# A change to a kernel

A Trainium2 kernel in raw Bass for eight cores. Each change is traced through the code before it is run; then its result is given, and at the end why.

## The inputs

From the reference program:

~~~python
kernel_name = 'mk_xattn_ffn_d2_seqx_r8_2c94a7'
~~~

The reference program's inputs, by name, type and shape, before any split over the cores:

~~~text
x: float32 [32, 128, 128]
ctx_1024: float32 [32, 128, 128]
L0_xattn_Wq: float32 [128, 128]
L0_xattn_bq: float32 [128]
L0_xattn_Wk: float32 [128, 128]
L0_xattn_bk: float32 [128]
L0_xattn_Wv: float32 [128, 128]
L0_xattn_bv: float32 [128]
L0_xattn_Wo: float32 [128, 128]
L0_xattn_bo: float32 [128]
L0_ffn_clip_x: float32 [1]
L0_ffn_clip_down: float32 [1]
L0_ffn_w_gate: float32 [352, 128]
L0_ffn_w_up: float32 [352, 128]
L0_ffn_w_down: float32 [128, 352]
L1_xattn_Wq: float32 [128, 128]
L1_xattn_Wk: float32 [128, 128]
L1_xattn_Wv: float32 [128, 128]
L1_xattn_bv: float32 [128]
L1_xattn_Wo: float32 [128, 128]
L1_xattn_bo: float32 [128]
L1_ffn_gate_w: float32 [16, 128]
L1_ffn_expert_bias: float32 [16]
L1_ffn_w1: float32 [16, 128, 128]
L1_ffn_w2: float32 [16, 128, 128]
L1_ffn_w3: float32 [16, 128, 128]
L1_ffn_sw1: float32 [128, 128]
L1_ffn_sw2: float32 [128, 128]
L1_ffn_sw3: float32 [128, 128]
~~~

## The kernel

This version passes the check below. Parts that the changes do not touch are left out, as marked.

~~~python
from contextlib import ExitStack, contextmanager
import concourse.bass as bass
from concourse import mybir
F32 = mybir.dt.float32
F16 = mybir.dt.float16
BF16 = mybir.dt.bfloat16
ALU = mybir.AluOpType
ACT = mybir.ActivationFunctionType
AX = mybir.AxisListType
P = 128
B = 32
S = 128
D = 128
H = 16
DK = D // H
HG = 4
NG = H // HG
CB = 4
CT = CB * S
# ... lines 20 to 22 left out
OB = B // CORES
# ... lines 24 to 27 left out
E = 16
TOPK = 4
R = HG * DK
# ... lines 31 to 39 left out
PACKED = P + 8 * D + 6 + HG
# ... lines 41 to 51 left out
def build(nc, x, ctxT, w, consts, outT):
    ds = bass.ds
    with ExitStack() as top:
        def sb(name, shape, dt=F32):
            return top.enter_context(nc.sbuf_tensor(name, shape, dt))
        def sem(name):
            return top.enter_context(nc.semaphore(name))
# ... lines 59 to 74 left out
        head_mask = columns[:, 6:6 + HG]
        packedb = sb("packedb", [P, P + 2 * HG * P], BF16)
        identb = packedb[:, 0:P]
        maskS, maskT = packedb[:, P:P + HG * P], packedb[:, P + HG * P:]
# ... lines 79 to 82 left out
        HL = sb("HL", [P, 2, 4, CT], F16)
        KD = sb("KD", [P, 2, HG, CT], F16)
        QDW = sb("QDW", [P, 2, NG * HG * CT // 2])
        QD = [QDW[:, u, :].bitcast(F16).rearrange("p (g h t) -> p g h t", g=NG, h=HG) for u in range(2)]
# ... lines 87 to 90 left out
        EXPERTS = E + 1
        n_w = EXPERTS * D
        w_hi, w_lo = (sb(f"experts_{part}", [P, 3 * n_w], F16) for part in ("hi", "lo"))
        SEL = sb("SEL", [2 * E, E, P], F16)
        GW = sb("GW", [P, E])
        EB = sb("EB", [P, E])
        sel_col = sb("sel_col", [2 * E, E])
        PS = top.enter_context(nc.psum_tensor("PS", [P, 8 * 512], F32))
        bank = [PS[:, n * 512:(n + 1) * 512] for n in range(8)]
        def chunk_root(dve, moments, b, step):
# ... lines 101 to 103 left out
            nc.vector.tensor_tensor(NWS[:, :], RSTD[:, :], RSTD[:, :], ALU.mult).then_inc(step, 1)
            dve.wait_ge(step, 3)
            nc.vector.tensor_tensor(NWS[:, :], NWS[:, :], VAR[:, :], ALU.mult).then_inc(step, 1)
            dve.wait_ge(step, 4)
            nc.vector.tensor_scalar(NWS[:, :], NWS[:, :], -0.5, 1.5, ALU.mult, ALU.add).then_inc(step, 1)
            dve.wait_ge(step, 5)
            nc.vector.tensor_tensor(RSTD[:, :], NWS[:, :], RSTD[:, :], ALU.mult).then_inc(step, 1)
# ... lines 111 to 114 left out
        q_hi, q_lo, k_hi, k_lo = range(4)
        RING_V = 3
        V_SLOT1 = NC % RING_V
        def k_stores(scratch, u):
            rows = scratch.rearrange("(m n d) t -> m d n t", n=3, d=DK)
            return [(rows[:, :, n, :], HL[:, u, part, :]) for n, part in ((0, k_hi), (2, k_hi), (1, k_lo))]
        def q_stores(scratch, u):
            rows = scratch.rearrange("(m n d) t -> m d n t", n=3, d=DK)
            return [(rows[:, :, n, :], HL[:, u, part, :]) for n, part in ((0, q_hi), (1, q_hi), (2, q_lo))]
        def k_loads(scratch, u):
            return [(KP[u][0:MROW, :, :], scratch.rearrange("(g r) t -> r g t", g=NG))]
        def q_loads(scratch, u):
            rows = scratch.rearrange("(g h r) t -> h r g t", g=NG, h=HG)
            step = MROW // HG
            return [(QD[u][step * h:step * (h + 1), :, h, :], rows[h]) for h in range(HG)]
        K_PIECE, V_PIECE, XT_PIECE, Q_PIECE = range(4)
# ... lines 131 to 133 left out
        def layer(L):
# ... lines 135 to 137 left out
            chunks = nb // CB
            TL = 3 if first else OB
            if first:
                PIECES = [(4 * c + p - (5 if c else 9), c, p) for c in range(chunks) for p in range(4)]
                PIECES += [(4 * chunks + p - 5, chunks, p) for p in (K_PIECE, V_PIECE)]
            else:
                PIECES = [(-2, 0, XT_PIECE), (-1, 0, Q_PIECE)]
            order = {(c, p): n for n, (_, c, p) in enumerate(PIECES)}
# ... lines 146 to 148 left out
            LOWS = [(c, p) for _, c, p in PIECES if p in (K_PIECE, Q_PIECE)]
            low_order = {cp: n for n, cp in enumerate(LOWS)}
# ... lines 151 to 154 left out
            LAST = nb + TL + 3
            def max_bank(b, half):
                if not first and (b, half) == (nb - 1, 1):
                    return 4
                return 2 * half if b < TL else 0
            def piece_bank(c, p):
                if first and (c, p) == (1, V_PIECE):
                    return bank[6]
                return bank[(0, 1, 6, 5)[p]] if first and c == 0 else bank[5]
            def q_slot(c):
                return c % 2
            def v_slot(c):
                return c % RING_V if first else V_SLOT1
            with ExitStack() as own:
                def osb(name, shape, dt=F32):
                    return own.enter_context(nc.sbuf_tensor(f"{name}{L}", shape, dt))
                XN = osb("XN", [P, 2, CB, D])
                XNT = osb("XNT", [P, 2, CT])
                PT = osb("PT", [P, 2, NG, HG * S])
                OT = osb("OT", [P, 2, 2 * S])
                M = osb("M", [P, 2, H])
                MT = osb("MT", [H, 2, S], F16)
                REC = osb("REC", [P, 2, H])
                OQ = osb("OQ", [P, 2, D])
                OF = osb("OF", [P, 2, S])
# ... lines 180 to 191 stand in the diff
                stored_q = [sem(f"q_stored{u}_{t}") for u in range(2)]
                prob_in = [sem(f"probs_operands_loaded{u}_{t}") for u in range(2)]
                s_mm, maxed = sem(f"scores_ready_{t}"), sem(f"maxima_taken_{t}")
                m_turned, m_kept = sem(f"maxima_turned_{t}"), sem(f"maxima_kept_{t}")
                m_in = [sem(f"maxima_row_loaded{u}_{t}") for u in range(2)]
                st_mm, exped = sem(f"scores_T_ready_{t}"), sem(f"probs_ready_{t}")
                pv, ot_kept, turned = sem(f"pv_done_{t}"), sem(f"out_T_kept_{t}"), sem(f"out_turned_{t}")
                recd, normed = sem(f"denominators_inverted_{t}"), sem(f"out_normalised_{t}")
                of_turned, of_kept = sem(f"out_F_turned_{t}"), sem(f"out_F_kept_{t}")
                proj, added = sem(f"out_projected_{t}"), sem(f"residual_added_{t}")
                otz = sem(f"out_bank_zeroed_{t}")
                root = sem(f"own_root_{t}")
                NPROB = (1 if first else 0) + HG
                def wait(eng, semaphore, value):
                    if value > 0:
                        eng.wait_ge(semaphore, value)
                def alive(b):
                    return 0 <= b < nb
                def late(s):
                    return not first and s == nb
                with nc.Block() as block:
                    @block.sync
                    def _(sp):
                        def load_ctx(c):
                            if c >= 2:
                                sp.wait_ge(piece_mm, order[c - 2, V_PIECE] + 1)
                            col = c % NC
                            sp.dma_start(CX[:, c % 2, :], ctxT[:, col * CT:(col + 1) * CT]).then_inc(cx_in[c % 2], 16)
                        def store(c, piece, stores, done):
                            sp.wait_ge(kept, order[c, piece] + 1)
                            for n, (dst, src) in enumerate(stores):
                                if n == len(stores) - 1:
                                    sp.wait_ge(low, low_order[c, piece] + 1)
                                sp.dma_start(dst, src).then_inc(done, 16)
                        def store_k(c):
                            store(c, K_PIECE, k_stores(k_scratch[c % 2], q_slot(c)), stored_k[c % 2])
                        def store_q(c):
                            store(c, Q_PIECE, q_stores(q_scratch[c % 2], q_slot(c)), stored_q[c % 2])
                        def load_k(c):
                            u = q_slot(c)
# ... lines 232 to 238 left out
                        def load_q(c):
                            u = q_slot(c)
# ... lines 241 to 247 left out
                        def store_maxima(b):
                            u, tok = q_slot(b // CB), slice(b % CB * S, (b % CB + 1) * S)
# ... lines 250 to 258 left out
                        for s in range(START, LAST):
                            for c in range(chunks + first):
# ... lines 261 to 264 left out
                                if first and c < chunks:
# ... lines 266 to 274 left out
                            if alive(s - 1):
# ... lines 276 to 279 left out
                        if first:
                            load_k(chunks)
                            u = q_slot(chunks)
                            sp.wait_ge(prob_in[u], 16 * (NPROB * (chunks // 2) + 1))
                    @block.gpsimd
                    def _(pool):
# ... lines 286 to 290 left out
                        def normalise(which, moments, aggregated, c, out, done):
# ... lines 292 to 294 left out
                            v, r = NWT[:, which, 0, :], NWT[:, which, 1, :]
                            pool.wait_ge(aggregated, (c + 1) * CB)
                            link(nc.gpsimd.tensor_tensor(v, var, CONST[:, 0, :], ALU.add))
                            link(nc.gpsimd.tensor_tensor(r, v, CONST[:, 1, :], ALU.pow))
                            link(nc.gpsimd.tensor_tensor(v, v, r, ALU.mult))
                            link(nc.gpsimd.tensor_tensor(v, v, r, ALU.mult))
                            link(nc.gpsimd.tensor_tensor(v, v, CONST[:, 1, :], ALU.mult))
                            link(nc.gpsimd.tensor_tensor(v, v, CONST[:, 2, :], ALU.add))
                            link(nc.gpsimd.tensor_tensor(r, r, v, ALU.mult))
                            link(nc.gpsimd.tensor_tensor(out, X[:, b, :], mean.unsqueeze(2).to_broadcast(full), ALU.subtract))
                            nc.gpsimd.tensor_tensor(out, out, r.unsqueeze(2).to_broadcast(full), ALU.mult).then_inc(done, 1)
                        def normalise_in(c):
                            if c >= 2:
                                pool.wait_ge(piece_mm, order[c - 2, XT_PIECE] + 1)
                            pool.wait_ge(xn0, c)
                            normalise(0, MV0, agg0, c, XN[:, c % 2], xn0)
                        def normalise_out(c):
                            normalise(1, MV1, agg1, c, XOWN[:, :, :] if c == 0 else X[:, c * CB:(c + 1) * CB, :], xn1)
                        def add_bias(c):
                            if first and c == 0:
                                pool.wait_ge(biases_made, 1)
                            pool.wait_ge(xn0, c + 1 if first else OB)
# ... lines 317 to 336 stand in the diff
                                if s == -3:
                                    nc.gpsimd.memset(QDW[:, 1, :], 0.0).then_inc(zeroed[1], 1)
                                for c in range(chunks):
                                    if c > 0 and s == 4 * c - 8:
                                        normalise_in(c)
                                    if s == 4 * c - 2:
# ... lines 343 to 357 stand in the diff
                            n = order[c, p]
                            u = q_slot(c)
                            out = piece_bank(c, p)
                            if not first or n >= 4 and (c, p) != (1, V_PIECE):
                                wait(pe, kept, n)
                                wait(pe, low, sum(order[cp] < n for cp in LOWS))
                            if first and (c, p) == (1, V_PIECE):
                                pe.wait_ge(kept, order[0, XT_PIECE] + 1)
                            if p == XT_PIECE:
                                for j in range(CB):
                                    pe.wait_ge(xn0, c + 1 if first else j + 1)
                                    ins = nc.tensor.transpose(out[:, j * S:(j + 1) * S], XN[:, u, j, :], identf)
                            weights = 1 if not first or c == chunks else 0
                            if p == K_PIECE:
                                pe.wait_ge(cx_in[u], 16 * (c // 2 + 1))
                                ins = nc.tensor.matmul(out[:, :], WK[:, weights, :], CX[:, u, :], start=True, stop=True)
                            if p == V_PIECE:
                                for j in range(CB):
                                    ins = nc.tensor.matmul(out[:, j * D:(j + 1) * D], CX[:, u, j * S:(j + 1) * S],
                                                           WV[:, weights, :], start=True, stop=True)
                            if p == Q_PIECE:
                                pe.wait_ge(kept, order[c, XT_PIECE] + 1)
                                ins = nc.tensor.matmul(out[:, :], WQ[:, weights, :], XNT[:, u, :], start=True, stop=True)
                            ins.then_inc(piece_mm, 1)
                        def scores(b, half):
                            c = b // CB
                            u, tok = q_slot(c), slice(b % CB * S, (b % CB + 1) * S)
                            at = max_bank(b, half)
                            if at < 4:
                                wait(pe, maxed, 2 * b + half - (1 if b < TL else 0))
                            else:
                                pe.wait_ge(kept, len(PIECES))
                                pe.wait_ge(low, len(LOWS))
                            for k in range(2):
                                if not first:
                                    nc.tensor.matmul(bank[at + k], identb, maskS, start=True, stop=False)
                            if half == 0 and b % CB == 0:
                                pe.wait_ge(kept, order[c, Q_PIECE] + 1)
                                if first:
                                    pe.wait_ge(spread, c + 1)
                            for k in range(2):
                                rows = slice(R * (2 * half + k), R * (2 * half + k + 1))
                                ins = nc.tensor.matmul(bank[at + k], HL[rows, u, q_hi, tok], KD[rows, u, :, tok],
                                                       start=first, stop=True, tile_position=(rows.start, 0))
                            ins.then_inc(s_mm, 1)
                        def scores_T(b, g):
                            c = b // CB
                            u, tok = q_slot(c), slice(b % CB * S, (b % CB + 1) * S)
                            if g == 0 and b == 0:
                                pe.wait_ge(maxed, 2 * TL if first else 2 * (nb - 1))
                            wait(pe, exped, b * NG + g - 1)
                            if not first:
                                nc.tensor.matmul(bank[2 + g % 2], identb, maskT, start=True, stop=False)
                            if g == 0:
                                if b % CB == 0:
                                    pe.wait_ge(prob_in[u], 16 * NPROB * (c // 2 + 1))
                                pe.wait_ge(m_in[b % 2], 16 * (b // 2 + 1))
                            nc.tensor.matmul(bank[2 + g % 2], KP[u][0:MROW + 1, g, tok], QD[u][0:MROW + 1, g, :, tok],
                                             start=first, stop=True).then_inc(st_mm, 1)
                        def turn_maxima(b):
                            pe.wait_ge(maxed, 2 * b + 2)
                            wait(pe, m_kept, b)
                            wait(pe, normed, b - TL)
                            if first and b == 0:
                                pe.wait_ge(kept, order[1, V_PIECE] + 1)
                            nc.tensor.transpose(bank[6][0:H, 0:S], M[:, b % 2, :], identf).then_inc(m_turned, 1)
                        def product_v(b):
# ... lines 425 to 427 left out
                            for half in range(2):
                                pe.wait_ge(exped, b * NG + 2 * half + 2)
                                for j in range(2):
                                    for c in range(HG):
                                        n = NP * half + 2 * c + j
                                        values = VR[:, v_slot(b // CB), b % CB].rearrange("p h v -> p (h v)")
                                        start = (n - j) * VS + j * VW
                                        ins = nc.tensor.matmul(bank[4][32 * c:32 * c + VS, half * S:(half + 1) * S],
                                                               values[:, start:start + VS],
                                                               PT[:, b % 2, n // HG, n % HG * S:(n % HG + 1) * S],
                                                               start=j == 0, stop=j == 1, tile_position=(0, 32 * c))
                                ins.then_inc(pv, 1)
                        def turn_out(b):
                            pe.wait_ge(ot_kept, b + 1)
                            wait(pe, m_kept, min(b + TL + 1, nb))
                            wait(pe, normed, b)
                            for half in range(2):
                                ins = nc.tensor.transpose(bank[6][:, half * S:(half + 1) * S],
                                                          OT[:, b % 2, half * S:(half + 1) * S], identf)
# ... lines 447 to 470 left out
                        for s in range(START, LAST):
                            t_, o = s - TL, s - TL - 1
                            if alive(s):
                                scores(s, 0)
                            if first and 0 <= s < TL:
                                warm(WARM_FILL)
                            if alive(t_):
                                scores_T(t_, 0)
                            if alive(o - 2):
                                project_out(o - 2)
                            if alive(t_):
                                scores_T(t_, 1)
                            if alive(s - 1) and not late(s):
                                turn_maxima(s - 1)
                            if alive(o):
                                product_v(o)
                            if alive(s):
                                scores(s, 1)
                            if alive(t_):
                                scores_T(t_, 2)
                            if first and 0 <= s < TL:
# ... lines 492 to 496 left out
                            if first and s == LAST - 1:
                                pe.wait_ge(maxed, 2 * nb)
                                pe.wait_ge(kept, len(PIECES))
                                pe.wait_ge(low, len(LOWS))
# ... lines 501 to 503 left out
                            if alive(t_):
                                scores_T(t_, 3)
                            if alive(o - 1):
                                turn_normed(o - 1)
                            if alive(o):
                                turn_out(o)
                    @block.scalar
                    def _(act):
                        def keep_piece(c, p):
                            u = q_slot(c)
                            weights = 1 if not first or c == chunks else 0
                            act.wait_ge(piece_mm, order[c, p] + 1)
# ... lines 516 to 518 left out
                            if p in (K_PIECE, Q_PIECE):
                                part, bias = (k_hi, 1) if p == K_PIECE else (q_hi, 0)
                                if first and c >= 2:
                                    if p == K_PIECE:
                                        act.wait_ge(stored_k[u], 48 * (c // 2))
                                        act.wait_ge(spread, c - 1)
                                    else:
                                        act.wait_ge(stored_q[u], 48 * (c // 2))
                                        act.wait_ge(s_mm, 2 * (c - 1) * CB)
                                ins = nc.scalar.activation(HL[:, u, part, :], src, ACT.Identity,
                                                           bias=bqk[:, weights, bias:bias + 1])
                            if p == V_PIECE:
# ... lines 531 to 534 left out
                                slot = V_SLOT1 if c == chunks else v_slot(c)
                                ins = nc.scalar.copy(VR[:, slot, :, :, 0:DK].rearrange("p b h d -> p (b h) d"),
                                                     src.rearrange("p (m d) -> p m d", d=DK))
                            ins.then_inc(kept, 1)
# ... lines 539 to 550 left out
                        def keep_out_F(b):
                            act.wait_ge(of_turned, b + 1)
                            wait(act, proj, b - 1)
                            nc.scalar.copy(OF[:, b % 2, :], bank[7][:, 0:S]).then_inc(of_kept, 1)
# ... lines 555 to 559 left out
                            act.wait_ge(const_made, 1)
                            nc.scalar.activation(SIG[:, 0:1], onesf[:, 0:1], ACT.Exp)
                        for s in range(START, LAST):
                            t_, o = s - TL, s - TL - 1
                            if first and s == -5:
                                nc.scalar.activation(QDW[:, 0, :], onesf[:, 0:1].to_broadcast([P, NG * HG * CT // 2]),
                                                     ACT.Copy, scale=0.0).then_inc(zeroed[0], 1)
                            if alive(t_):
                                probs(t_, 0)
                                probs(t_, 1)
                            if alive(s - 1) and not late(s):
                                keep_maxima(s - 1)
                            if alive(o):
                                keep_out_T(o)
                            if alive(t_):
                                probs(t_, 2)
                            if late(s):
                                keep_maxima(s - 1)
                            for c, p in at_step.get(s, []):
                                keep_piece(c, p)
                            if first and s == 2:
                                act.wait_ge(biases_mm, 1)
# ... lines 582 to 591 stand in the diff
                    def _(dve):
                        def stats_in(b):
                            if b % CB == 0:
                                dve.wait_ge(x_in[b // CB], 16)
                            nc.vector.bn_stats(STATS[:, 0, b, :], X[:, b, :]).then_inc(st0, 1)
                        def moments_in(b):
                            dve.wait_ge(st0, b + 1)
                            nc.vector.bn_aggr(MV0[:, b, :], STATS[:, 0, b, :]).then_inc(agg0, 1)
                        def make_low(c, p):
                            weights = 1 if not first or c == chunks else 0
                            u = q_slot(c)
                            part, bias = (k_hi, 1) if p == K_PIECE else (q_hi, 0)
# ... lines 604 to 618 stand in the diff
                            out = bank[6][:, 0:2 * S].rearrange("p (h v) -> p h v", v=HV)
                            nc.vector.reciprocal(REC[:, b % 2, :].unsqueeze(2), out[:, :, DK:DK + 1]).then_inc(recd, 1)
                            dve.wait_ge(recd, b + 1)
                            nc.vector.tensor_tensor(OQ[:, b % 2, :].rearrange("p (h d) -> p h d", d=DK), out[:, :, 0:DK],
                                                    REC[:, b % 2, :].unsqueeze(2).to_broadcast([P, H, DK]),
                                                    ALU.mult).then_inc(normed, 1)
                        def maxima(b, half):
                            if half == 0:
                                wait(dve, m_turned, b - 1)
                            dve.wait_ge(s_mm, 2 * b + half + 1)
                            at = 512 * max_bank(b, half)
                            nc.vector.tensor_reduce(M[:, b % 2, 2 * HG * half:2 * HG * (half + 1)],
                                                    PS[:, at:at + 1024].rearrange("p (h t) -> p h t", t=S),
                                                    AX.X, ALU.max).then_inc(maxed, 1)
                        def residual(b):
                            if b % CB == 0:
                                dve.wait_ge(biased, b // CB + 1)
                            dve.wait_ge(proj, b + 1)
                            nc.vector.tensor_tensor(X[:, b, :], bank[7][:, S:S + D], X[:, b, :], ALU.add).then_inc(added, 1)
                        def stats_out(b):
                            dve.wait_ge(added, b + 1)
                            nc.vector.bn_stats(STATS[:, 1, b, :], X[:, b, :]).then_inc(st1, 1)
# ... lines 641 to 649 left out
                        def normalise_own():
                            chunk_root(dve, MV0, 0, root)
                            for b in range(OB):
                                ins = nc.vector.tensor_scalar(XN[:, 0, b, :], X[:, b, :], MEAN[:, b:b + 1],
                                                              RSTD[:, b:b + 1], ALU.subtract, ALU.mult)
# ... lines 655 to 660 left out
                        for s in range(START, LAST):
                            o = s - TL - 1
                            if first and s == START + OB:
                                prepare_biases(dve)
                            if s == (START + OB if first else nb):
                                wait(dve, maxed, 0 if first else 2 * nb)
                                nc.vector.memset(bank[4][:, 0:2 * S], 0.0).then_inc(otz, 1)
                            if alive(o - 1):
                                normalise(o - 1)
                            if alive(s):
                                maxima(s, 0)
                            if alive(o - 2):
                                residual(o - 2)
                            for b in stats_step.get(s, []):
                                stats_in(b)
                            if alive(o - 2):
                                stats_out(o - 2)
                            if alive(s):
                                maxima(s, 1)
                            for b in stats_step.get(s, []):
                                moments_in(b)
                                if b == OB - 1:
                                    dve.wait_ge(agg0, OB)
# ... lines 684 to 692 stand in the diff
                            if first:
                                for weight_step in weight_steps[2 * max(s - WEIGHTS_FROM, 0):2 * max(s + 1 - WEIGHTS_FROM, 0)]:
                                    weight_step()
                                for c in range(chunks - 1):
                                    if s == 4 * c + CB + TL + 6:
                                        chunk_max(c)
                        if first:
                            for weight_step in weight_steps[2 * (LAST - WEIGHTS_FROM):]:
                                weight_step()
                            for c in range(chunks - 1):
                                if 4 * c + CB + TL + 6 >= LAST:
                                    chunk_max(c)
                            c = chunks - 1
                            dve.wait_ge(agg1, nb)
                            chunk_root(dve, MV1, c * CB, last_root)
                            dve.wait_ge(xn1, chunks - 1)
                            for b in range(c * CB, nb):
                                ins = nc.vector.tensor_scalar(X[:, b, :], X[:, b, :], MEAN[:, b - c * CB:b - c * CB + 1],
                                                              RSTD[:, b - c * CB:b - c * CB + 1], ALU.subtract, ALU.mult)
                            ins.then_inc(xn1, 1)
                            chunk_max(c)
        SIG = sb("SIG", [P, 2])
# ... lines 715 to 753 left out
        def prepare_biases(dve):
            dve.wait_ge(packed_in, 16 * len(packed_loads))
            for L in range(2):
                ins = nc.vector.tensor_scalar(BVW[:, L, :], identf, 0.0, bvc[:, L:L + 1], ALU.mult, ALU.add)
# ... lines 758 to 761 left out
        def prepare_biases(dve):
            dve.wait_ge(packed_in, 16 * len(packed_loads))
            for L in range(2):
                ins = nc.vector.tensor_scalar(BVW[:, L, :], identf, 0.0, bvc[:, L:L + 1], ALU.mult, ALU.add)
# ... lines 766 to 778 left out
        def ffn_weights_vector(dve):
# ... lines 780 to 791 left out
            def scales():
                linked()
                link(nc.vector.tensor_scalar(SW[:, :], SW[:, :], 1.0 / QMAX, None, ALU.mult))
# ... lines 795 to 797 left out
            def round_tiles(k):
                def stage():
                    linked()
                    for m in range(k * NI, (k + 1) * NI):
                        rows = WR[0:ROWS[m % NI], m, :]
                        ins = nc.vector.tensor_scalar(rows, rows, ISW[0:ROWS[m % NI], m:m + 1], MAGIC, ALU.mult, ALU.add)
                    link(ins)
                return stage
            def round_down():
                link(nc.vector.tensor_scalar(WDR[:, :], WDR[:, :], ISW[:, 2 * NI:], MAGIC, ALU.mult, ALU.add))
            def clip_tiles():
                linked()
                nc.vector.tensor_scalar(WR[:, :, :], WR[:, :, :], MAGIC, QMAX, ALU.subtract, ALU.min).then_inc(quantised, 1)
            def clip_down():
                nc.vector.tensor_scalar(WDR[:, :], WDR[:, :], MAGIC, QMAX, ALU.subtract, ALU.min).then_inc(quantised, 1)
            def diagonal():
                nc.vector.tensor_scalar(sd_diag[:, :], identf, SW[:, 2 * NI:], None, ALU.mult).then_inc(sd_made, 1)
            def select_columns():
                link(nc.vector.scalar_tensor_tensor(sel_col[:, :], identf[0:2 * E, E:2 * E], 1.0 / LOSCALE,
                                                    identf[0:2 * E, 0:E], ALU.mult, ALU.add))
            def select(part):
                def stage():
                    if part == 0:
                        linked()
                    e = slice(part * E // 2, (part + 1) * E // 2)
                    nc.vector.tensor_copy(SEL[:, e, :], sel_col[:, e].unsqueeze(2).to_broadcast([2 * E, E // 2, P]))
# ... lines 824 to 849 left out
        def ffn():
# ... lines 851 to 854 left out
            with ExitStack() as own:
                def osb(name, shape, dt=F32):
                    return own.enter_context(nc.sbuf_tensor(name, shape, dt))
                QX = osb("QX", [P, 2, CB, D])
                XQ = osb("XQ", [P, 2, CT], BF16)
                SL = osb("SL", [P, RING, CT])
                UL = osb("UL", [P, 2, CT])
                HS = osb("HS", [P, 2, NI, CT])
                HQ = osb("HQ", [P, NI, CT], BF16)
                YB = osb("YB", [P, OB, D])
                CM = osb("CM", [P, NI, NC])
                CMS, RS = osb("CMS", [P, NI]), osb("RS", [P, NI])
# ... lines 867 to 896 left out
                with nc.Block() as block:
                    @block.vector
                    def _(dve):
# ... lines 900 to 908 left out
                        def activation_scale(which, done):
                            link(nc.vector.tensor_scalar(SACT[:, which:which + 1], amax_bank[:, P:P + 1], SIG[:, which:which + 1],
                                                         1.0 / QMAX, ALU.mult, ALU.mult))
                            link(nc.vector.reciprocal(INV[:, which:which + 1], SACT[:, which:which + 1]))
                        def product(n, i):
# ... lines 914 to 916 left out
                            nc.vector.tensor_tensor(hidden_of(n)[:, i, :], up_bank[m % RING], SL[:, m % RING, :],
                                                    ALU.mult).then_inc(hid, 1)
# ... lines 919 to 932 left out
                        nc.vector.tensor_scalar(SWX[:, :], SW[:, 0:2 * NI], SACT[:, 0:1], None, ALU.mult).then_inc(x_scale, 1)
# ... lines 934 to 945 left out
                        link(nc.vector.tensor_tensor(CMS[:, :], CMS[:, :], SWX[:, NI:], ALU.mult))
# ... lines 947 to 950 left out
                        link(nc.vector.tensor_scalar(RS[:, :], SWX[:, NI:], INV[:, 1:2], None, ALU.mult))
# ... lines 952 to 954 left out
                        link(nc.vector.tensor_scalar(last, last, RS[0:rows, LAST_TILE:], MAGIC, ALU.mult, ALU.add))
                        link(nc.vector.tensor_scalar(last, last, MAGIC + QMAX, MAGIC - QMAX - 1.0, ALU.min, ALU.max))
                        nc.vector.tensor_scalar(HQ[0:rows, LAST_TILE, :], last, MAGIC, None, ALU.subtract).then_inc(h_last, 1)
# ... lines 958 to 963 left out
                        link(nc.vector.scalar_tensor_tensor(YB[:, :, :], out, SACT[:, 1:2],
                                                            SDB[:, :].unsqueeze(1).to_broadcast([P, OB, D]),
                                                            ALU.mult, ALU.mult))
# ... lines 967 to 974 left out
                    def _(pool):
# ... lines 976 to 980 left out
                        def product(n):
# ... lines 982 to 986 left out
                            nc.gpsimd.tensor_tensor(hidden_of(n)[0:rows, LAST_TILE, :], UL[0:rows, n % 2, :],
                                                    SL[0:rows, m % RING, :], ALU.mult).then_inc(hid_last, 1)
# ... lines 989 to 1074 left out
        W1, W3, W2 = ([part[:, n * n_w:(n + 1) * n_w].rearrange("p (e i) -> p e i", i=D) for part in (w_hi, w_lo)]
                      for n in range(3))
        def moe():
            TOK = OB * S
            EN = E + 1
            SHARED = E
            order = [SHARED] + list(range(E))
            AHEAD = 3
            RING = AHEAD + 2
            SLOTS = 4
            POOL_LOWS = EN - 2
            with ExitStack() as own:
                def osb(name, shape, dt=F32):
                    return own.enter_context(nc.sbuf_tensor(name, shape, dt))
                XN = osb("XNR", [P, OB, D])
                XT = osb("XTR", [P, TOK])
                XH, XL = osb("XHR", [P, TOK], F16), osb("XLR", [P, TOK], F16)
                T8 = osb("T8", [P, OB, 8])
                RAW, ABOVE, EQ, SC = (osb(n, [P, OB, E]) for n in ("RAW", "ABOVE", "EQ", "SC"))
                BI, CUT = osb("BI", [P, OB, E + TOPK]), osb("CUT", [P, OB, E + TOPK])
                CNT = osb("CNT", [P, OB])
                GH = osb("GH", [P, OB, E], F16)
                GP = osb("GP", [P, OB, 2 * E])
                GT = osb("GT", [2 * E, TOK], F16)
                SL = osb("SLE", [P, 2, TOK])
                HU = osb("HU", [P, RING, TOK])
                HE = osb("HE", [P, SLOTS, TOK])
                HH, HL = (osb(n, [P, SLOTS, TOK], F16) for n in ("HH", "HLE"))
                YT = osb("YT", [P, TOK])
# ... lines 1104 to 1106 left out
                gate_mm, up_mm, spread, down = sem("e_gate_mm"), sem("e_up_mm"), sem("gates_spread"), sem("e_down_mm")
# ... lines 1108 to 1111 left out
                full = [P, OB, E]
# ... lines 1113 to 1118 left out
                def make_low(engine, j):
                    return engine.tensor_tensor(HL[:, j % SLOTS, :], HE[:, j % SLOTS, :], HH[:, j % SLOTS, :], ALU.subtract)
                with nc.Block() as block:
                    @block.tensor
                    def _(pe):
                        def split_product(out, weights, e, hi, lo, first, last):
                            nc.tensor.matmul(out, weights[0][:, e, :], hi, start=first, stop=False, skip_group_check=True)
                            nc.tensor.matmul(out, weights[0][:, e, :], lo, start=False, stop=False, skip_group_check=True)
                            return nc.tensor.matmul(out, weights[1][:, e, :], hi, start=False, stop=last,
                                                    skip_group_check=True)
                        def gate_up(j):
                            k, e = j % 2, order[j]
# ... lines 1131 to 1136 left out
                        def spread_gates(j):
                            e = order[j]
# ... lines 1139 to 1144 left out
                            nc.tensor.matmul(gbanks[j % 2][:, :], SEL[:, e, :], GT[:, :],
                                             start=True, stop=True).then_inc(spread, 1)
                        def down_mm(j):
                            k = j % SLOTS
                            low_made(pe, j)
                            ins = split_product(ybank[:, :], W2, order[j], HH[:, k, :], HL[:, k, :], j == 0, j == EN - 1)
# ... lines 1151 to 1161 left out
                        for b in range(OB):
                            ins = nc.tensor.matmul(gbanks[0][:, b * E:(b + 1) * E], XT[:, b * S:(b + 1) * S], GW[:, :],
# ... lines 1164 to 1169 left out
                        for b in range(OB):
                            ins = nc.tensor.transpose(rbank[0:2 * E, b * S:(b + 1) * S], GP[:, b, :], identf)
# ... lines 1172 to 1184 left out
                    def _(act):
# ... lines 1186 to 1207 left out
                        nc.scalar.copy(GT[:, :], rbank[0:2 * E, :]).then_inc(g_kept, 1)
# ... lines 1209 to 1226 left out
                    def _(dve):
# ... lines 1228 to 1232 left out
                        def make_product(j):
# ... lines 1234 to 1237 left out
                            nc.vector.tensor_tensor(HU[:, j % RING, :], bank[2 + j % 2][:, :], SL[:, j % 2, :],
                                                    ALU.mult).then_inc(product, 1)
                        def gate(j):
# ... lines 1241 to 1243 left out
                            if order[j] == SHARED:
                                ins = nc.vector.tensor_copy(HE[:, j % SLOTS, :], HU[:, j % RING, :])
                            else:
                                dve.wait_ge(spread, j)
                                ins = nc.vector.tensor_tensor(HE[:, j % SLOTS, :], HU[:, j % RING, :],
                                                              gbanks[j % 2][:, :], ALU.mult)
                            ins.then_inc(hid, 1)
                        nc.vector.memset(BI[:, :, E:], -BIG)
                        chunk_root(dve, MV1, 0, root)
                        for b in range(OB):
                            nc.vector.tensor_scalar(XN[:, b, :], X[:, b, :], MEAN[:, b:b + 1], RSTD[:, b:b + 1],
                                                    ALU.subtract, ALU.mult).then_inc(xn, 1)
                        dve.wait_ge(x_hi, 1)
                        nc.vector.tensor_tensor(XL[:, :], rbank[:, :], XH[:, :], ALU.subtract).then_inc(x_lo, 1)
                        dve.wait_ge(logits, 1)
                        nc.vector.tensor_copy(RAW[:, :, :], gbanks[0][:, 0:OB * E])
                        link(nc.vector.tensor_tensor(BI[:, :, 0:E], gbanks[0][:, 0:OB * E].rearrange("p (b e) -> p b e", b=OB),
                                                     EB[:, :].unsqueeze(1).to_broadcast(full), ALU.add))
                        for b in range(OB):
                            ins = nc.vector.max(T8[:, b, :], BI[:, b, 0:E])
# ... lines 1264 to 1268 left out
                        link(nc.vector.tensor_tensor(ABOVE[:, :, :], CUT[:, :, 0:E], BI[:, :, 0:E], ALU.is_equal))
                        link(nc.vector.scalar_tensor_tensor(SC[:, :, :], ABOVE[:, :, :], -BIG, RAW[:, :, :],
                                                            ALU.mult, ALU.add))
                        link(nc.vector.tensor_reduce(CNT[:, :], SC[:, :, :], AX.X, ALU.max))
                        nc.vector.tensor_tensor(SC[:, :, :], SC[:, :, :], CNT[:, :].unsqueeze(2).to_broadcast(full),
                                                ALU.subtract).then_inc(ex, 1)
# ... lines 1275 to 1278 left out
                        link(nc.vector.tensor_tensor(EQ[:, :, :], EQ[:, :, :], CNT[:, :].unsqueeze(2).to_broadcast(full),
                                                     ALU.mult))
                        link(nc.vector.tensor_copy(GH[:, :, :], EQ[:, :, :]))
                        nc.vector.tensor_copy(GP[:, :, 0:E], GH[:, :, :])
                        link(nc.vector.tensor_tensor(GP[:, :, E:], EQ[:, :, :], GH[:, :, :], ALU.subtract))
                        nc.vector.tensor_scalar(GP[:, :, E:], GP[:, :, E:], LOSCALE, None, ALU.mult).then_inc(gates, 1)
# ... lines 1285 to 1300 left out
def kernel(**inputs):
# ... lines 1302 to 1314 left out
    place = np.arange(P)[:, None] // DK % HG
    columns += [(place == np.arange(HG)[None]).astype(np.float32)]
    shared = {
        "packed": np.concatenate(columns, 1),
        "packedb": np.concatenate([np.eye(P)] + [neg] * HG + [neg.T] * HG, 1).astype(ml_dtypes.bfloat16),
# ... lines 1320 to 1329 left out
    for core in range(CORES):
# ... lines 1331 to 1344 left out
~~~

## The check

Each version is built for the chip and then run in the instruction-level simulator with its race detector on. The run must end, and the outputs must be finite and agree with the reference within bounds. A version can fail by a data race, a semaphore race, a deadlock, NaN or inf, wrong values, a read of memory that it has not written, or a refusal by the build. The simulator fills memory that was never written with NaN and refuses most reads of bytes that still belong to an earlier tile.

## Change 1, to the kernel above

~~~diff
--- before.py
+++ after.py
@@ -180,12 +180,13 @@
                 if first:
                     CX = osb("CX", [P, 2, CT])
                     NWT = osb("NWT", [P, 2, 2, CB])
-                    w_raw = osb("w_raw", [P, n_w])
-                    w_in, w_split = sem("expert_weights_loaded"), sem("expert_weights_split")
                     cx_in = [sem(f"ctx_loaded{u}") for u in range(2)]
                     st0, agg0, xn1, pstep = sem("stats_in"), sem("moments_in"), sem("x_out_normed"), sem("norm_step")
                     spread, last_root = sem("k_spread"), sem("last_root")
                     stored_k = [sem(f"k_stored{u}") for u in range(2)]
+                else:
+                    w_raw = osb("w_raw", [P, 2, n_w])
+                    w_in, w_split = [sem(f"expert_weights_loaded{n}") for n in range(3)], sem("expert_weights_split")
                 st1, agg1 = sem(f"stats_out_{t}"), sem(f"moments_out_{t}")
                 xn0, biased = sem(f"x_normed_{t}"), sem(f"x_biased_{t}")
                 piece_mm, kept, low = (sem(f"{n}_{t}") for n in ("piece_mm", "piece_kept", "low_made"))
@@ -317,20 +318,29 @@
                             xs = X[:, c * CB:(c + 1) * CB, :]
                             nc.gpsimd.tensor_tensor(xs, xs, BO[:, L, :].unsqueeze(1).to_broadcast([P, CB, D]),
                                                     ALU.add).then_inc(biased, 1)
+                        def spread_k(c):
+                            u = q_slot(c)
+                            pool.wait_ge(kept, order[c, K_PIECE] + 1)
+                            if c >= 2:
+                                pool.wait_ge(s_mm, 2 * (c - 1) * CB)
+                            for h in range(HG):
+                                ins = nc.gpsimd.tensor_scalar(KD[:, u, h, :], HL[:, u, k_hi, :], head_mask[:, h:h + 1],
+                                                              None, ALU.mult)
+                            ins.then_inc(spread, 1)
                         def split_weights(n):
                             a, b = (("w1", "sw1"), ("w3", "sw3"), ("w2", "sw2"))[n]
                             hi, lo = (part[:, n * n_w:(n + 1) * n_w] for part in (w_hi, w_lo))
-                            pool.wait_ge(w_in, 32 * (n + 1))
-                            nc.gpsimd.tensor_copy(hi, w_raw[:, :]).then_inc(w_split, 1)
+                            pool.wait_ge(w_in[n], 32)
+                            nc.gpsimd.tensor_copy(hi, w_raw[:, n % 2, :]).then_inc(w_split, 1)
                             pool.wait_ge(w_split, 2 * n + 1)
-                            nc.gpsimd.tensor_tensor(lo, w_raw[:, :], hi, ALU.subtract).then_inc(w_split, 1)
+                            nc.gpsimd.tensor_tensor(lo, w_raw[:, n % 2, :], hi, ALU.subtract).then_inc(w_split, 1)
                         def load_weights(n):
                             a, b = (("w1", "sw1"), ("w3", "sw3"), ("w2", "sw2"))[n]
-                            if n:
-                                pool.wait_ge(w_split, 2 * n)
-                            raw = w_raw[:, :].rearrange("p (e i) -> p e i", i=D)
-                            pool.dma_start(raw[:, 0:E, :], w[a]).then_inc(w_in, 16)
-                            pool.dma_start(raw[:, E, :], w[b]).then_inc(w_in, 16)
+                            if n >= 2:
+                                pool.wait_ge(w_split, 2 * (n - 1))
+                            raw = w_raw[:, n % 2, :].rearrange("p (e i) -> p e i", i=D)
+                            pool.dma_start(raw[:, 0:E, :], w[a]).then_inc(w_in[n], 16)
+                            pool.dma_start(raw[:, E, :], w[b]).then_inc(w_in[n], 16)
                         if first:
                             prepare_pool(pool, root)
                             for s in range(START, LAST + 3):
@@ -343,15 +353,19 @@
                                         add_bias(c)
                                     if c < chunks - 1 and s == 4 * c + CB + TL + 3:
                                         normalise_out(c)
-                                for n in range(3):
-                                    if s == 4 + 8 * n:
-                                        load_weights(n)
-                                    if s == 7 + 8 * n:
-                                        split_weights(n)
+                                for c in range(chunks + 1):
+                                    if s == (4 * c - 4 if c > 1 else (-8, TL)[c]):
+                                        spread_k(c)
                             own_power(pool, last_root)
                         else:
+                            load_weights(0)
+                            load_weights(1)
                             own_power(pool, root)
                             add_bias(0)
+                            split_weights(0)
+                            load_weights(2)
+                            split_weights(1)
+                            split_weights(2)
                     @block.tensor
                     def _(pe):
                         def piece(c, p):
@@ -582,10 +596,10 @@
                                 nc.scalar.copy(BO[:, :, :], bank[7][:, 0:2 * D]).then_inc(biases_made, 1)
                                 act.wait_ge(clips_in, 16 * len(clip_loads))
                                 nc.scalar.activation(SIG[:, :], clips[:, :], ACT.Exp, scale=-1.0).then_inc(expd, 1)
+                            if alive(o - 1):
+                                keep_out_F(o - 1)
                             if alive(t_):
                                 probs(t_, 3)
-                            if alive(o - 1):
-                                keep_out_F(o - 1)
                         if first:
                             ffn_weights_act(act)
                     @block.vector
@@ -604,15 +618,6 @@
                             dve.wait_ge(kept, order[c, p] + 1)
                             nc.vector.scalar_tensor_tensor(HL[:, u, part + 1, :], piece_bank(c, p), bqk[:, weights, bias:bias + 1],
                                                            HL[:, u, part, :], ALU.add, ALU.subtract).then_inc(low, 1)
-                        def spread_k(c):
-                            u = q_slot(c)
-                            dve.wait_ge(kept, order[c, K_PIECE] + 1)
-                            if c >= 2:
-                                dve.wait_ge(s_mm, 2 * (c - 1) * CB)
-                            for h in range(HG):
-                                ins = nc.vector.tensor_scalar(KD[:, u, h, :], HL[:, u, k_hi, :], head_mask[:, h:h + 1],
-                                                              None, ALU.mult)
-                            ins.then_inc(spread, 1)
                         def normalise(b):
                             dve.wait_ge(turned, b + 1)
                             wait(dve, of_turned, b - 1)
@@ -684,9 +689,6 @@
                                     normalise_own()
                             if alive(o - 2):
                                 moments_out(o - 2)
-                            for c in range(chunks + 1 if first else 0):
-                                if s == (4 * c - 4 if c > 1 else (-8, TL)[c]):
-                                    spread_k(c)
                             for c, p in at_step.get(s, []):
                                 if (c, p) in low_order:
                                     make_low(c, p)
~~~

### Trace

1. The diff, hunk by hunk:
- Declarations: `w_raw` leaves the first layer and becomes `[P, 2, n_w]` in the other layer. `w_in` becomes three semaphores.
- Pool helpers: `spread_k` is now a gpsimd function (reads HL `k_hi` and `head_mask`, writes KD, increments `spread`). `split_weights` and `load_weights` index slot `n % 2` and use `w_in[n]`.
- Pool schedule: in the first layer, weight steps are replaced by `spread_k`. In the second layer: loads 0 and 1, `own_power`, `add_bias`, split 0, load 2, splits 1 and 2.
- ACT: `keep_out_F(o - 1)` moves ahead of `probs(t_, 3)` (bank 7, OF).
- DVE: definition and calls of `spread_k` removed.

2. Names. `w_in`, `w_split` and `w_raw` exist only when `first` is false, and their functions are called only there. `spread` exists only when `first` is true. PE waits on it under `if first:`, ACT under `if first and c >= 2`, and pool calls it in the first branch. No printed line uses a missing name.

3. Space. n_w = 17*128 = 2176, so one fp32 slot is 8704 bytes per partition. The first layer drops from 12864 bytes (w_raw, CX 4096, NWT 64) to 4160. The second has 17408, so the per-layer maximum of these items grows by 4544 bytes. The complete sum cannot be formed from printed lines. Large visible items (QDW 32768, the expert halves 26112, PT 16384, HL and KD 8192 each) with the 17408 leave considerable room below roughly 208 KiB.

4. Weight slots. Loads 0 and 1 fill slots 0 and 1 in full: `raw[:, 0:E, :]` and `raw[:, E, :]`. Split 0 waits `w_in[0]` at 32, which only its own two DMAs can reach. The copy makes `w_split` 1, the wait asks 2*0+1 = 1, and the subtract makes 2. Load 2 overwrites slot 0: does it wait for both readers? `pool.wait_ge(w_split, 2 * (n - 1))` gives 2, hence both are finished. Split 1: copy to 3, wait 3, subtract to 4. Split 2: `w_in[2]` at 32, copy to 5, wait 5, subtract to 6. A shared load semaphore would have been ambiguous with two loads in flight; the three separate ones remove that.

5. Are the halves ready for `moe`? The final subtract is followed by no wait within the block, so the handoff to PE rests on the block's end. W1, W3 and W2 are matmul operands in `moe`, in a later block. All six DMAs are waited on, so only engine work remains. KD for chunk 8 had the same handoff across blocks, since second-layer `scores` has no `spread` wait. The lines of the builder that end a block are not visible; ordinary engine work crossing it is the kernel's existing design.

6. `spread_k` operands on gpsimd: fp16 [128,512] in and out in SBUF, with an fp32 `[P,1]` scalar. No PSUM is touched. Four heads write disjoint KD columns, and only the last instruction increments. Could an earlier head be unfinished? The Trainium skill's GPSIMD page says an instruction completes only when all eight cores have, and each core takes its queue in order. The warning there about cores not forming a barrier concerns reading another core's output; these four read only HL and the mask, at their own partitions.

7. `head_mask` is read by a new engine. DVE had `packed_in` waited in `prepare_biases`; pool has no printed wait of that kind. Pool does wait `kept`, set by an ACT instruction that reads `bqk`, after a K matmul that reads WK. The width `PACKED = P + 8 * D + 6 + HG` fits six bias columns next to the mask, so a loaded bias column suggests a loaded mask. The PE load wait is in omitted lines.

8. KD and HL hazards. For c=2, slot 0 is rewritten after `s_mm` 8, the 8 half-scores of batches 0 to 3. For c=8, after 56, batches 0 to 27. ACT overwrites `k_hi` for c only after `spread` c-1, which covers chunk c-2. PE reads KD after `spread` c+1. All counts match the moved code.

9. Can pool now block in a cycle? First trips: step -8 waits K piece 0, kept at ACT step -9 and needing nothing from a later pool step. `normalise_in(1)` at -4 and the memset at -3 follow. At -2, `add_bias(0)` waits `biases_made`, produced by ACT at step 2, so pool stalls there. PE steps 0 to 2 need only `spread` 1 and `xn0` 2, both supplied by -4. Pool then runs `normalise_in(2)` at 0, `add_bias(1)` at 2 and `spread_k(1)` at 3. PE demands `spread` 2 at step 4, `scores(4, 0)`. ACT step 2 does not need that, so this closes.

10. Middle trip, c=4, step 12: `normalise_in(5)` comes first in the same pool step and needs XT of chunk 3 (step 9) and `agg0` 24. Then K piece 4 (step 11) and `s_mm` 24 (batch 11, step 11). PE needs `spread` 5 at step 16. If DVE took chunk 5's statistics at step 16 or later, after `maxima(16, 0)`, a cycle would form. `stats_step` is left out; its finish by step 12 is what the step numbering intends. Step 10's `normalise_out(0)` needs DVE step 9. The last spread, c=8 at step 28, needs `s_mm` 56, step 27, and blocks no first-layer score.

11. ACT move. At step s, `keep_out_F(o - 1)` waits PE's `turn_normed(o - 1)`, issued after `scores_T(t_, 3)`. Does that transpose score need `probs(t_, 3)`? It waits `exped` at 4t_+2, met by `probs(t_, 1)`. `product_v(o)` needs at most 4o+4, the previous step's probabilities. DVE `normalise(o - 1)` needs `turned` from PE step s-1, and `turn_out(o - 1)` needs `m_kept` s-1, kept at ACT step s-1. Pieces of step s are kept before `keep_out_F`. `proj` at o-2 means output o-3, from the previous step. No dependency reaches `probs(t_, 3)`. The body of `turn_normed` is omitted. Bank 7 hazards remain under the same semaphores, since the waits travel with the function.

12. Weighing. No printed line gives a certain fault. The riskiest new access is gpsimd writing KD while PE consumes it, closed by `pool.wait_ge(s_mm, 2 * (c - 1) * CB)` and `pe.wait_ge(spread, c + 1)`. Remaining doubt lies in the hidden statistics schedule (deadlock), the mask load order and space. The forecast is a pass.

Verdict before the run: it passes the check (chance of passing: 79 in 100).

### Result

The version failed with a data race.

~~~text
PsumBankConflict: PSUM bank conflict (core 0): PE WRITE(PS) and the earlier DVE READ(PS) both use PSUM bank 0, partitions 0-31, and nothing orders them: the earlier instruction is DVE instruction #24 and engine PE is only synchronized with DVE instructions through #23.
Prior Instruction I-3273 : DVE TensorScalarPtr wait:S[piece_kept_L0]>=1 out=[dt.float16@HL_set+1536:[[4096, 128], [1, 512]]] in=[dt.float32@PS_set:[[4096, 128], [1, 512]], dt.float32@packed_set+1153:[[1162, 128], [1, 1]], dt.float16@HL_set+1024:[[4096, 128], [1, 512]]] op0=AluOpType.add reverse0=False op1=AluOpType.subtract reverse1=False apply_transpose=False is_tensor_scalar_addr=False is_scalar_tensor_tensor=True is_tensor_tensor_scan=False negate_second_output=False  update:S[low_made_L0]++1
Current Instruction I-692 :  PE Matmult wait:S[k_spread]>=1 out=[dt.float32@PS_set:[[4096, 128], [1, 512]]] in=[dt.float16@KD_set:[[4096, 32], [512, 4], [1, 128]], dt.float16@HL_set:[[4096, 32], [1, 128]]] start_tensor_calc=True stop_tensor_calc=True tile_size=(32, 128) tile_position=(0, 0) 
~~~

## Trying a fix

The message pairs PE matmul I-692, waiting `k_spread` >= 1, with DVE instruction #24 (I-3273), waiting `piece_kept_L0` >= 1. The first is `scores(0, 0)` writing `bank[0]`; the second is `make_low(0, K_PIECE)` reading it, because `piece_bank(0, K_PIECE)` is also `bank[0]`. PE is synchronized only through DVE #23. Before the change, DVE ran `make_low` and then `spread_k`, so `spread` 1 also proved that read finished. The Pool `spread_k` waits only for `kept`, an ACT count, so its increment says nothing about that DVE read. Moving `spread_k` to Pool, with its unchanged `spread` wait, set this off. PE must take the lost edge from `low`. Waiting in `scores` repairs the consumer for every chunk; a `low` wait in Pool would delay the spread without need.

~~~diff
--- before.py
+++ after.py
@@ -409,4 +409,5 @@
                                 pe.wait_ge(kept, order[c, Q_PIECE] + 1)
                                 if first:
+                                    pe.wait_ge(low, low_order[c, K_PIECE] + 1)
                                     pe.wait_ge(spread, c + 1)
                             for k in range(2):
~~~

`low_order[0, K_PIECE] + 1` is 1, the increment carried by DVE #24, so the write to bank 0 follows its read. For chunk c the count is 2c + 1, which the old DVE spread already implied, so this wait adds no dependency that the passing kernel lacked. No space changes. Remaining risks are a mask load unordered with Pool, another edge once carried by `spread` into left-out lines, and a Pool cycle over the hidden statistics schedule. Chance of passing: 82 in 100.

The patched version passed the check.

The run confirms that the added `low` wait closes the reported conflict; the patched version was not run on a chip. It cures the fault and keeps every spread on Pool. Only chunk 0 needs the wait: for later chunks PE's Q `piece` already waited for that `low` count. "Waits only for `kept`" is true of chunk 0; from chunk 2 on Pool also has `pool.wait_ge(s_mm, 2 * (c - 1) * CB)`.

## Why change 1 failed

A semaphore wait orders only what came before the increment it counts. The deciding rule is the message's, and the Trainium skill's PSUM page agrees: a TensorE write and a VectorE read meeting in one bank and quadrant raise `PSUM_COLLISION` and return wrong data. Before the change, the K piece's step was -9 and the DVE spread ran at -8, so `pe.wait_ge(spread, c + 1)` protected bank 0's read as well as KD. A run on the chip could end with that error and a wrong `k_lo` if the two overlap; this was not run.

The trace in hindsight. Step 8 fell short. Its counts are right, but it followed `spread` only as a guard of KD and HL and closed with "All counts match the moved code". It assumed the semaphore meant the same after its producer moved from DVE to Pool. Step 12 repeated this by naming `pe.wait_ge(spread, c + 1)` as one of two closing lines for KD alone; its list of remaining doubts left PSUM out, and its forecast of a pass was wrong.

No step visited bank 0. Three printed lines raise the suspicion: `return bank[(0, 1, 6, 5)[p]] if first and c == 0 else bank[5]`, `return 2 * half if b < TL else 0`, and `make_low` reading `piece_bank(c, p)`. In `scores`, the branch `at < 4` waits only on `maxed`, and `wait(pe, maxed, 2 * b + half - (1 if b < TL else 0))` asks -1 for the first score, hence nothing. The printed `low` waits of PE stand in the other branch, in `piece` (in the first layer for n of at least 4, chunk 1's V piece excepted) and at step `LAST - 1`; where PE calls `piece` is in left-out lines, but the message shows that none of these waits held PE before the first score. The patched version puts one there. Steps 4 to 7 and 11 recount correctly.

To carry over. When a semaphore's increment moves to another engine, list every earlier read or write by the old engine that its waiters relied on, PSUM banks included, and find another wait that covers each one.
